# A change to a kernel

A Trainium2 kernel in Tile for eight cores. Each change is traced through the code before it is run; then its result is given, and at the end why.

## The inputs

From the reference program:

~~~python
kernel_name = 'mk_macaron_d1_jaxref_r8_6e2d94'
~~~

The reference program's inputs, by name, type and shape, before any split over the cores:

~~~text
L0_attn_x: bfloat16 [1, 2048, 128]
L0_attn_norm1_w: bfloat16 [128]
L0_attn_norm1_b: bfloat16 [128]
L0_attn_norm2_w: bfloat16 [128]
L0_attn_norm2_b: bfloat16 [128]
L0_attn_wq: bfloat16 [128, 128]
L0_attn_wk: bfloat16 [128, 128]
L0_attn_wv: bfloat16 [128, 128]
L0_attn_wo: bfloat16 [128, 128]
L0_attn_w1: bfloat16 [512, 128]
L0_attn_b1: bfloat16 [512]
L0_attn_w2: bfloat16 [128, 512]
L0_attn_b2: bfloat16 [128]
L0_attn_ls1: bfloat16 [128]
L0_attn_ls2: bfloat16 [128]
L0_ffn_Wr: bfloat16 [128, 8]
L0_ffn_Wu: bfloat16 [7, 128, 512]
L0_ffn_Wg: bfloat16 [7, 128, 512]
L0_ffn_Wd: bfloat16 [7, 512, 128]
L0_ffn_Wu_s: bfloat16 [128, 512]
L0_ffn_Wg_s: bfloat16 [128, 512]
L0_ffn_Wd_s: bfloat16 [512, 128]
~~~

## The kernel

This version passes the check below. Parts that the changes do not touch are left out, as marked.

~~~python
import numpy as np
import concourse.bass as bass
import concourse.tile as tile
from concourse import mybir
from concourse.kernels.custom_comms.mesh import tile_mesh_allgather_device
F = mybir.dt.float32
B = mybir.dt.bfloat16
H = mybir.dt.float16
I32 = mybir.dt.int32
ACT = mybir.ActivationFunctionType
OP = mybir.AluOpType
AX = mybir.AxisListType
EPS = 1e-5
WINDOW = 125
CAP = 64
NS = 7 * CAP
RT8 = float(np.sqrt(8.0))
def input_shard_spec():
    return {"L0_attn_x": (None, ("core_a", "core_b", "hbm"), None)}
def _consts():
    import ml_dtypes
    i = np.arange(128)
# ... lines 23 to 25 left out
    for e in range(128):
        j = e % 8
        if j < 4:
            rm[e + 4, e] = -1.0
        else:
            rm[e - 4, e] = 1.0
    own = ((i[None, :] - i[:, None] >= 0) & (i[None, :] - i[:, None] < WINDOW)).astype(np.float64)
    prev = ((i[None, :] + 128 - i[:, None]) < WINDOW).astype(np.float64)
    hd = i // 8
    before = (hd // 4) * 4 + (hd % 4 + 3) % 4
# ... lines 36 to 46 left out
    for c in range(8):
        t = np.arange(256) + c * 256
        f = t[None, :] * inv[i % 4][:, None]
        fh = (t[None, 0:128] - 128) * inv[i % 4][:, None]
        tabh[c] = np.concatenate([np.cos(fh), np.sin(fh)], 1)
        tab[c, :, 0:256] = np.cos(f)
        tab[c, :, 256:512] = np.sin(f)
        tab[c, :, 512:640] = prev * (1.0 if c > 0 else 0.0)
        tab[c, :, 640:642] = 1.0 if c > 0 else 0.0
    return c1, c2, cf, tab.astype(np.float16), tabh.astype(np.float16)
class K:
    pass
def rsqrt(k, out, v, eps):
    k.nc.vector.tensor_scalar(out, v, eps, None, OP.add)
    k.nc.gpsimd.tensor_tensor(out, out, k.mhalf[:, 0:out.shape[1]], OP.pow)
def early_stats(k, src):
    nc = k.nc
    nc.vector.bn_stats(k.st[:, 1, :], src[:, 1, :])
    nc.vector.bn_aggr(k.mv[:, 1, :], k.st[:, 1, :])
    rsqrt(k, k.r[:, 1:2], k.mv[:, 1, 1:2], EPS)
class Warm:
    def __init__(self, k):
        self.k, self.t = k, k.pp.tile([128, 512], F, name="warm", tag="a")
    def __call__(self, n):
        for _ in range(n):
            self.k.nc.tensor.matmul(self.t[:, 0:128], lhsT=self.k.ones[:], rhs=self.k.ones[:], start=True, stop=True)
class Acc:
    def __init__(self, nc):
        self.nc, self.start = nc, True
    def __call__(self, out, lhsT, rhs, stop=False):
        self.nc.tensor.matmul(out, lhsT=lhsT, rhs=rhs, start=self.start, stop=stop, skip_group_check=True)
        self.start = False
def moe(k, src, last, hooks, warm):
    nc, tc, wp, pp, dp = k.nc, k.tc, k.wp, k.pp, k.dp
    sfx = "_m2" if last else "_m1"
    def hook(n):
        if n in hooks:
            hooks[n]()
    st, mv, r = k.st, k.mv, k.r
    z = dp.tile([128, 2, 128], B, name="z" + sfx)
    m = dp.tile([128, 2], F, name="m" + sfx)
    mb = m[:].unsqueeze(2).broadcast_to([128, 2, 8])
    oh = dp.tile([128, 2, 8], B, name="oh" + sfx)
    def stats(b):
        nc.vector.bn_stats(st[:, b, :], src[:, b, :])
        nc.vector.bn_aggr(mv[:, b, :], st[:, b, :])
    def onehot():
        nc.vector.reduce_max(m[:], L[:], axis=AX.X)
        nc.vector.tensor_tensor(oh[:], L[:], mb, OP.is_ge)
    def zb(b):
        nc.vector.tensor_scalar(z[:, b, :], src[:, b, :], mv[:, b, 0:1], r[:, b:b + 1], OP.subtract, OP.mult)
        nc.tensor.transpose(zp[:, b * 128:(b + 1) * 128], z[:, b, :], k.ident)
    zp = pp.tile([128, 256], B, name="zp", tag="b")
    R = pp.tile([128, 2, 8], F, name="R", tag="b")
    nc.tensor.matmul(R[:], lhsT=k.ones[0:1, :], rhs=k.base[0:1, 0:2, :], start=True, stop=False)
    if last:
        L = k.L
        onehot()
        k.late_x2()
        nc.vector.bn_stats(st[:, 0, :], src[:, 0, :])
    else:
        tp = pp.tile([128, 256], B, name="tpb", tag="b")
        xT = dp.tile([128, 256], B, name="xTb")
        for b in range(2):
            nc.tensor.transpose(tp[:, b * 128:(b + 1) * 128], src[:, b, :], k.ident)
        warm(4)
        stats(0)
        stats(1)
        rsqrt(k, r[:], mv[:, :, 1], EPS)
        hook("router")
        nc.vector.tensor_copy(xT[:], tp[:])
        L = pp.tile([128, 2, 8], F, name="L", tag="b")
        for b in range(2):
            nc.tensor.matmul(L[:, b, :], lhsT=xT[:, b * 128:(b + 1) * 128], rhs=k.Wr_hi[:], start=True, stop=False)
            nc.tensor.matmul(L[:, b, :], lhsT=xT[:, b * 128:(b + 1) * 128], rhs=k.Wr_lo[:], start=False, stop=True)
        warm(3)
        onehot()
    nc.tensor.matmul(R[:], lhsT=k.ustrict, rhs=oh[:], start=False, stop=False)
    nc.tensor.matmul(R[:, 1, :], lhsT=k.ones[:], rhs=oh[:, 0, :], start=False, stop=True)
    warm(11 if last else 3)
    sl = dp.tile([128, 2, 8], F, name="sl" + sfx)
    slot = dp.tile([128, 2], F, name="slot" + sfx)
    ta = dp.tile([128, 2, 8], F, name="ta" + sfx)
    tb = dp.tile([128, 2, 8], F, name="tb" + sfx)
    P = dp.tile([128, 2, NS], B, name="P" + sfx)
    slot_h = dp.tile([128, 2], H, name="sloth" + sfx)
    zT = dp.tile([128, 256], B, name="zT" + sfx)
    srow = pp.tile([128, 256], F, name="srow", tag="b")
    xg = [pp.tile([128, w], F, name="xg", tag="b") for w in (4 * CAP, 3 * CAP)]
    xs = dp.tile([128, NS], B, name="xs" + sfx)
    def pm(lo, hi):
        for b in range(2):
            nc.vector.tensor_scalar(P[:, b, lo:hi], k.iota_h[:, lo:hi], slot[:, b:b + 1], None, OP.is_equal)
    def gather(i):
        lo, hi = ((0, 4 * CAP), (4 * CAP, NS))[i]
        for b in range(2):
            nc.tensor.matmul(xg[i][:], lhsT=z[:, b, :], rhs=P[:, b, lo:hi], start=(b == 0), stop=(b == 1))
    if last:
        nc.vector.tensor_tensor(sl[:], oh[:], R[:], OP.mult)
        nc.vector.bn_aggr(mv[:, 0, :], st[:, 0, :])
        nc.vector.tensor_reduce(slot[:], sl[:], axis=AX.X, op=OP.add)
        rsqrt(k, r[:, 0:1], mv[:, 0, 1:2], EPS)
        nc.vector.tensor_tensor(ta[:], mb, L[:], OP.subtract)
        zb(1)
        warm(4)
        pm(0, 4 * CAP)
        zb(0)
    else:
        zb(0)
        nc.vector.tensor_tensor(sl[:], oh[:], R[:], OP.mult)
        zb(1)
        warm(4)
        nc.vector.tensor_reduce(slot[:], sl[:], axis=AX.X, op=OP.add)
        nc.vector.tensor_tensor(ta[:], mb, L[:], OP.subtract)
        pm(0, 4 * CAP)
    nc.scalar.copy(zT[:], zp[:])
    gather(0)
    pm(4 * CAP, NS)
    gather(1)
    nc.vector.tensor_copy(slot_h[:], slot[:])
    nc.gpsimd.tensor_tensor(ta[:], ta[:], r[:].unsqueeze(2).broadcast_to([128, 2, 8]), OP.mult)
    nc.scalar.copy(xs[:, 0:4 * CAP], xg[0][:])
    nc.scalar.activation(tb[:], ta[:], ACT.Tanh, scale=0.5)
    nc.vector.tensor_copy(xs[:, 4 * CAP:], xg[1][:])
    hs = dp.tile([128, 4, 256], B, name="hs" + sfx)
    tiles = {}
    def shA(cc):
        ag, au = tiles["s", cc] = [pp.tile([128, 512], F, name="a", tag="a") for _ in range(2)]
        for a, W in ((ag, k.Wg_s), (au, k.Wu_s)):
            for c in range(2):
                nc.tensor.matmul(a[:, c * 256:(c + 1) * 256], lhsT=W[:, 2 * cc + c::4], rhs=zT[:], start=True, stop=True)
    def shS(cc):
        ag, au = tiles["s", cc]
        s = dp.tile([128, 512], B, name="s" + sfx, tag="s", bufs=3)
        nc.scalar.activation(s[:], ag[:], ACT.Silu)
        nc.vector.scalar_tensor_tensor(hs[:, 2 * cc:2 * cc + 2, :].rearrange("p c t -> p (c t)"), s[:], 0.5, au[:], OP.mult, OP.mult)
    shA(0)
    nc.gpsimd.tensor_scalar(ta[:], tb[:], 1.0, None, OP.add)
    nc.gpsimd.tensor_scalar(tb[:], tb[:], -1.0, 1.0, OP.mult, OP.add)
    nc.vector.reciprocal(ta[:], ta[:])
    nc.gpsimd.tensor_tensor(ta[:], ta[:], tb[:], OP.mult)
    shS(0)
    shA(1)
    for b in range(2):
        nc.tensor.matmul(srow[:, b * 128:(b + 1) * 128], lhsT=slot_h[:, b:b + 1].broadcast_to([128, 128]), rhs=k.ident, start=True, stop=True)
    p = dp.tile([128, 2], F, name="p" + sfx)
    nc.vector.tensor_reduce(p[:], ta[:], axis=AX.X, op=OP.add)
    ph = dp.tile([128, 2], H, name="ph" + sfx)
# ... lines 195 to 197 left out
    srow_h = dp.tile([128, 256], H, name="srowh" + sfx)
    nc.scalar.copy(srow_h[:], srow[:])
    PT = dp.tile([128, 4, 256], B, name="PT" + sfx)
    tok = (lambda b: slice(b, None, 2)) if last else (lambda b: slice(b * 128, (b + 1) * 128))
    y = dp.tile([128, 4, 128], B, name="y" + sfx)
    ps = dp.tile([128, 4], F, name="psl" + sfx)
    pq = pp.tile([128, 4], F, name="pq", tag="b")
    yp = pp.tile([128, 4, 128], F, name="yp", tag="b")
    acc = pp.tile([128, 2, 128], F, name="acc", tag="b")
    add = Acc(nc)
    hts = {}
    NE = (2, 2, 2, 1)
    if last:
        k.oh2 = oh
    else:
        k.oh1 = oh
    def eA(g):
        ag, au = tiles["e", g] = [pp.tile([128, 512], F, name="a", tag="a") for _ in range(2)]
        for a, W in ((ag, k.Wg), (au, k.Wu)):
            for i in range(NE[g]):
                e = 2 * g + i
                for c in range(4):
                    o = (i * 4 + c) * CAP
                    nc.tensor.matmul(a[:, o:o + CAP], lhsT=W[:, e, c::4], rhs=xs[:, e * CAP:(e + 1) * CAP], start=True, stop=True)
    def eS(g):
        (ag, au), w = tiles["e", g], NE[g] * CAP
        s = dp.tile([128, 512], B, name="s" + sfx, tag="s", bufs=3)
        nc.scalar.activation(s[:, 0:4 * w], ag[:, 0:4 * w], ACT.Silu)
        h = hts[g] = dp.tile([128, 512], B, name="h" + sfx, tag="h", bufs=3)
        nc.vector.tensor_tensor(h[:, 0:4 * w], s[:, 0:4 * w], au[:, 0:4 * w], OP.mult)
    def eD(g):
        for i in range(NE[g]):
            for c in range(4):
                o = (i * 4 + c) * CAP
                nc.tensor.matmul(yp[i * CAP:(i + 1) * CAP, g, :], lhsT=hts[g][:, o:o + CAP], rhs=k.Wd[:, 2 * g + i, c, :], start=(c == 0), stop=(c == 3))
    def eY(g):
        w = NE[g] * CAP
        nc.scalar.activation(y[0:w, g, :], yp[0:w, g, :], ACT.Copy, scale=ps[0:w, g:g + 1])
    def eC(g):
        w = NE[g] * CAP
        for b in range(2):
            add(acc[:, b, :], PT[0:w, g, tok(b)], y[0:w, g, :], stop=(g == 3))
    def ePT(g):
        w = NE[g] * CAP
        eng = nc.gpsimd if g else nc.vector
        eng.tensor_scalar(PT[0:w, g, :], srow_h[0:w, :], float(g * 128), k.iota_p[0:w, 0:1], OP.subtract, OP.is_equal)
    eA(0)
    for gg in range(4):
# ... lines 246 to 261 left out
    eY(0)
    if last:
        for b in range(2):
            for q in range(2):
                add(acc[64 * q:64 * q + 64, b, :], k.ident_f[:, b::2], src[:, q, :])
        eA(3)
        eD(1)
# ... lines 269 to 271 left out
        flags(k)
    else:
        add(acc[:], k.ident, src[:])
        hook("prep")
        eD(1)
# ... lines 277 to 286 left out
    eC(3)
    return acc
def flags(k):
    nc, dp = k.nc, k.dp
    cnt = k.pp.tile([128, 48], F, name="cnt", tag="b")
    nc.tensor.matmul(cnt[:], lhsT=k.ones[0:1, :], rhs=k.lim[:], start=True, stop=False)
    for i, oh in enumerate((k.oh1, k.oh2)):
        for b in range(2):
            nc.tensor.matmul(cnt[:, 8 * i:8 * i + 8], lhsT=k.ones[:], rhs=oh[:, b, :], start=False, stop=False)
    nc.tensor.matmul(cnt[:, 16:48], lhsT=k.ones[:], rhs=k.bad, start=False, stop=True)
    fl = dp.tile([128, 2], F, name="fl")
    flb = dp.tile([128, 2], B, name="flb")
    nc.vector.tensor_reduce(fl[:, 0:1], cnt[:, 0:16], axis=AX.X, op=OP.add)
    nc.vector.reduce_max(fl[:, 1:2], cnt[:], axis=AX.X)
    nc.vector.tensor_scalar(flb[:], fl[:, 0:1].broadcast_to([128, 2]), float(512 - 2 * (7 * CAP + 4096)), fl[:, 1:2], OP.subtract, OP.max)
    tile_mesh_allgather_device(k.tc, k.flx[:], flb[:], "R p f -> S p R f", replica_groups=[list(range(8))])
def attention(k, x1, hooks):
    nc, tc, wp, pp, dp = k.nc, k.tc, k.wp, k.pp, k.dp
    warm = Warm(k)
    st = dp.tile([128, 2, 6], F, name="sta")
    mv = dp.tile([128, 2, 2], F, name="mva")
    for b in range(2):
        nc.vector.bn_stats(st[:, b, :], x1[:, b, :])
    for b in range(2):
        nc.vector.bn_aggr(mv[:, b, :], st[:, b, :])
    r1 = dp.tile([128, 2], F, name="r1")
    r12 = dp.tile([128, 2], F, name="r12")
    rsqrt(k, r12[:], mv[:, :, 1], EPS * EPS / (1.0 + EPS))
    rsqrt(k, r1[:], mv[:, :, 1], EPS)
    x1s = dp.tile([128, 2, 128], F, name="x1s")
    nc.vector.tensor_copy(x1s[:], x1[:])
    hooks["weights"]()
    hooks["ffn_w1"]()
    warm(2)
    zh = dp.tile([128, 2, 128], B, name="zh")
    zhp = pp.tile([128, 256], B, name="zhp", tag="b")
    hT = dp.tile([128, 256], B, name="hT")
    for b in range(2):
        nc.vector.tensor_scalar(zh[:, b, :], x1[:, b, :], mv[:, b, 0:1], r12[:, b:b + 1], OP.subtract, OP.mult)
        nc.tensor.transpose(zhp[:, b * 128:(b + 1) * 128], zh[:, b, :], k.ident)
    hooks["ffn_w2"]()
    nc.vector.tensor_scalar(hT[:], zhp[:], k.vec[:, 0:1], k.vec[:, 1:2], OP.mult, OP.add)
    zr = dp.tile([128, 2, 128], F, name="zr")
    raw = pp.tile([128, 2, 256], F, name="raw", tag="b")
    rot = pp.tile([128, 2, 256], F, name="rot", tag="b")
# ... lines 332 to 334 left out
    vp = pp.tile([128, 2, 128], F, name="vp", tag="b")
# ... lines 336 to 338 left out
    sq = dp.tile([128, 2, 256], B, name="sq")
    trot = dp.tile([128, 2, 256], B, name="trot")
    traw = dp.tile([128, 2, 256], B, name="traw")
    kqr = dp.tile([128, 2, 256], B, name="kqr")
    kr, qr = kqr[:, 0, :], kqr[:, 1, :]
    kmx = dp.tile([128, 2], F, name="kmx")
    kq = dp.tile([128, 2], F, name="kq")
# ... lines 346 to 349 left out
    nc.vector.tensor_copy(k.hflag[:], k.tab[:, 640:641])
    nc.gpsimd.tensor_scalar(k.qmaskh[:], k.qmask, k.hflag[:, 0:1], None, OP.mult)
    knqn = pp.tile([128, 2, 2, 128], F, name="knqn", tag="b")
    kn, qn = knqn[:, 0], knqn[:, 1]
    nc.tensor.matmul(knqn[:], lhsT=k.bdrot, rhs=sq[:], start=True, stop=True)
    nc.scalar.copy(hx[:, 128:256], vp[:, 1, :])
    warm(8)
    nc.vector.tensor_tensor(traw[:], raw[:], cos, OP.mult)
    nc.vector.reduce_max(kmx[:], kn, axis=AX.X)
# ... lines 359 to 361 left out
    km = dp.tile([128, 4, 3, 128], B, name="km")
    va = dp.tile([128, 3, 16, 9], B, name="va")
    nc.gpsimd.memset(va[:, :, :, 8:9], 1.0)
    qm = dp.tile([128, 2, 2, 128], B, name="qm")
    bnd = dp.tile([128, 2, 128], F, name="bnd")
    def shift_a(qb):
        nc.scalar.activation(bnd[:, qb, :], qn[:, qb, :], ACT.Ln, scale=kq[:, qb:qb + 1], bias=k.tiny[:, 0:1])
        nc.scalar.activation(bnd[:, qb, :], bnd[:, qb, :], ACT.Exp, scale=0.5)
    def shift_b(qb, q, eng):
        eng.tensor_scalar(qm[:, qb, q, :], qr[:, qb * 128:qb * 128 + 128], (k.meven, k.modd)[q], (k.codd, k.ceven)[q], OP.mult, OP.add)
    def shift_c(qb):
        for q, mk in ((0, k.nodd), (1, k.neven)):
            nc.vector.scalar_tensor_tensor(qm[:, qb, q, :], bnd[:, qb, :], mk, qm[:, qb, q, :], OP.mult, OP.add)
    kr2 = kr.rearrange("p (b t) -> p b t", b=2)
    def qmk(j):
        j = j % 4
        return k.qmask[:, j:j + 1]
    shift_a(1)
    shift_b(1, 0, nc.gpsimd)
    shift_b(1, 1, nc.vector)
    nc.vector.tensor_scalar(km[:, 0, 1:3, :], kr2, qmk(0), qmk(1), OP.mult, OP.add)
# ... lines 383 to 385 left out
    shift_c(1)
    nc.gpsimd.tensor_copy(hx[:, 256:257], kmx[:, 1:2])
    nc.gpsimd.tensor_copy(hx[:, 0:128], kr[:, 128:256])
    nc.vector.tensor_copy(va[:, 1:3, :, 0:8], vp[:].rearrange("p b (h d) -> p b h d", d=8))
    with tc.collective(replica_groups=[list(range(8))], shared_outs=[k.every[:]], sems=1) as cc:
        (recv,) = cc.sems
        cc.remote_dma_broadcast_einops(k.every[:], hx[:], remote_sem=recv, repeat="R p f -> S p R f")
        for q in range(2):
            shift_b(0, q, nc.gpsimd)
        cc.wait_inc(recv, 16, acquire=[k.every[:]])
    halo = lambda a, b: k.every[:, bass.ds(k.hslot, 1), a:b].rearrange("p a f -> p (a f)")
    nc.gpsimd.tensor_scalar(kq[:, 0:1], halo(256, 257), k.hflag[:, 0:1], kmx[:, 0:1], OP.mult, OP.max)
    for j in range(4):
        nc.gpsimd.tensor_scalar(km[:, j, 0, :], halo(0, 128), k.qmaskh[:, j:j + 1], qmk(j + 1), OP.mult, OP.add)
    nc.gpsimd.tensor_copy(va[:, 0, :, 0:8], halo(128, 256).rearrange("p (h d) -> p h d", d=8))
    for b in (1, 0):
        nc.gpsimd.tensor_scalar(zr[:, b, :], x1s[:, b, :], mv[:, b, 0:1], r1[:, b:b + 1], OP.subtract, OP.mult)
    for b in (1, 0):
        nc.gpsimd.tensor_tensor(x1s[:, b, :], x1s[:, b, :], k.b2bc[:], OP.add)
    xb = dp.tile([128, 2, 128], F, name="xb")
    h2T = dp.tile([128, 2, 128], B, name="h2T")
    chunks = [(qb, kb, g) for qb, kb in ((1, 1), (1, 2), (0, 1), (0, 0)) for g in range(4)]
    sc, Pt, ops, opa = {}, {}, {}, {}
    def cS(c):
        for i in range(2):
            sc[c + i] = pp.tile([128, 512], F, name="s", tag="a")
        for j in range(4):
            for i in range(2):
                qb, kb, g = chunks[c + i]
                nc.tensor.matmul(sc[c + i][:, j * 128:(j + 1) * 128], lhsT=km[32 * g:32 * g + 32, j, kb, :],
                                 rhs=qm[32 * g:32 * g + 32, qb, j % 2, :], start=True, stop=True)
    def cE(c):
        P = Pt[c] = dp.tile([128, 4, 128], B, name="Pa", tag="Pa", bufs=8)
        nc.scalar.activation(P[:].rearrange("p h q -> p (h q)"), sc[c][:], ACT.Exp, scale=1.0 / RT8)
    def cM(c):
        qb, kb, g = chunks[c]
        mask = k.own if kb == qb + 1 else (k.tab[:, 512:640] if qb == 0 else k.prev)
        nc.vector.tensor_tensor(Pt[c][:], Pt[c][:], mask.unsqueeze(1).broadcast_to([128, 4, 128]), OP.mult)
    def cV(c):
        qb, kb, g = chunks[c]
        if qb not in ops:
            ops[qb] = pp.tile([128, 16, 9], F, name="op", tag="b")
            opa[qb] = Acc(nc)
        for h in range(4):
            opa[qb](ops[qb][:, g * 4 + h, :], Pt[c][:, h, :], va[:, kb, g * 4 + h, :], stop=(c % 8 >= 4))
    rd = dp.tile([128, 2, 16], F, name="rd")
    bad = dp.tile([128, 2, 16], B, name="bad")
    k.bad = bad[:].rearrange("p a b -> p (a b)")
    o = dp.tile([128, 2, 128], B, name="o")
    oT = dp.tile([128, 2, 128], B, name="oT")
    st2 = dp.tile([128, 2, 6], F, name="st2")
    mv2 = dp.tile([128, 2, 2], F, name="mv2")
    rb = dp.tile([128, 2], F, name="rb")
    zb = dp.tile([128, 2, 128], B, name="zb")
    fps, fos = {}, {}
    xbT = dp.tile([128, 2, 128], F, name="xbT")
    def t1(qb):
        op = ops[qb]
        nc.vector.reciprocal(rd[:, qb, :], op[:, :, 8])
        nc.gpsimd.tensor_scalar(bad[:, qb, :], rd[:, qb, :], 1e30, None, OP.is_gt)
        nc.vector.tensor_tensor(o[:, qb, :].rearrange("p (h d) -> p h d", d=8), op[:, :, 0:8], rd[:, qb, :].unsqueeze(2).broadcast_to([128, 16, 8]), OP.mult)
    aos = {}
    def t2a(qb):
        ao = aos[qb] = pp.tile([128, 128], F, name="ao", tag="b")
        nc.tensor.matmul(ao[:], lhsT=k.ident_f[:], rhs=zr[:, qb, :], start=True, stop=False)
    def t2(qb):
        oTp = pp.tile([128, 128], B, name="oTp", tag="b")
        nc.tensor.transpose(oTp[:], o[:, qb, :], k.ident)
        nc.vector.tensor_copy(oT[:, qb, :], oTp[:])
        nc.tensor.matmul(aos[qb][:], lhsT=oT[:, qb, :], rhs=k.woT[:], start=False, stop=True)
    def t3(qb):
        ao = aos[qb]
        nc.vector.bn_stats(st2[:, qb, :], ao[:])
        nc.vector.bn_aggr(mv2[:, qb, :], st2[:, qb, :])
        rsqrt(k, rb[:, qb:qb + 1], mv2[:, qb, 1:2], EPS)
        nc.vector.tensor_tensor(xb[:, qb, :], x1s[:, qb, :], ao[:], OP.add)
    def t4(qb):
        nc.vector.tensor_scalar(zb[:, qb, :], aos[qb][:], mv2[:, qb, 0:1], rb[:, qb:qb + 1], OP.subtract, OP.mult)
        zbp = pp.tile([128, 128], B, name="zbp", tag="b")
        nc.tensor.transpose(zbp[:], zb[:, qb, :], k.ident)
        return zbp
    def t4b(qb):
        fp = fps[qb] = pp.tile([128, 4, 128], F, name="fp", tag="a")
        fadd = fps[qb, 0] = Acc(nc)
        for c in range(4):
            fadd(fp[:, c, :], k.b1row[0:1, c::4], k.ones[0:1, :])
    def t5(qb, zbp):
        nc.vector.tensor_scalar(h2T[:, qb, :], zbp[:], k.vec[:, 2:3], k.vec[:, 3:4], OP.mult, OP.add)
        for c in range(4):
            fps[qb, 0](fps[qb][:, c, :], k.w1T[:, c, :], h2T[:, qb, :], stop=True)
    def t6a(qb):
        xbp = pp.tile([128, 128], F, name="xbp", tag="b")
        nc.tensor.transpose(xbp[:], xb[:, qb, :], k.ident_f[:])
        return xbp
    def t6b(qb, xbp):
        nc.vector.tensor_copy(xbT[:, qb, :], xbp[:])
    def t6(qb):
        t6b(qb, t6a(qb))
    cS(0)
    cS(2)
    def step(c):
        if c == 3:
            hooks["router2"]()
        elif c == 9:
            t1(1)
            t2a(1)
        elif c == 12:
            t2(1)
        elif c == 14:
            t2a(0)
    for c in range(16):
        cE(c)
        if c == 3:
            nc.scalar.activation(bnd[:, 0, :], qn[:, 0, :], ACT.Ln, scale=kq[:, 0:1], bias=k.tiny[:, 0:1])
        if c == 4:
            nc.scalar.activation(bnd[:, 0, :], bnd[:, 0, :], ACT.Exp, scale=0.5)
        if c == 15:
            nc.scalar.preload_act_table(ACT.Gelu)
        if c == 5:
            shift_c(0)
        cM(c)
        if c > 1:
            cV(c - 2)
        if c % 2 == 1 and c + 3 < 16:
            cS(c + 3)
        step(c)
    cV(14)
    cV(15)
    t3(1)
    t4b(1)
    t1(0)
    zbp = t4(1)
    t2(0)
    xbp = t6a(1)
    t5(1, zbp)
    fT = dp.tile([128, 2, 4, 128], B, name="fT")
    nc.scalar.activation(fT[:, 1], fps[1][:], ACT.Gelu)
    warm = Warm(k)
    t3(0)
    t6b(1, xbp)
    t4b(0)
    warm(4)
    x2 = dp.tile([128, 2, 128], F, name="x2")
    k.L = pp.tile([128, 2, 8], F, name="L2", tag="b")
    def f0(qb):
        fo = fos[qb] = pp.tile([128, 128], F, name="fo", tag="b")
        nc.tensor.matmul(k.L[:, qb, :], lhsT=xbT[:, qb, :], rhs=k.Wr_c[:], start=True, stop=False)
    def f1(qb):
        fo = fos[qb]
        for c in range(4):
            nc.tensor.matmul(k.L[:, qb, :], lhsT=fT[:, qb, c, :], rhs=k.w2r[:, c, :], start=False, stop=(c == 3))
        for c in range(4):
            nc.tensor.matmul(fo[:], lhsT=fT[:, qb, c, :], rhs=k.w2T[:, c, :], start=(c == 0), stop=(c == 3))
    f0(1)
    zbp = t4(0)
    xbp = t6a(0)
    f1(1)
    t5(0, zbp)
    nc.vector.tensor_tensor(x2[:, 1, :], fos[1][:], xb[:, 1, :], OP.add)
    t6b(0, xbp)
    f0(0)
    warm(3)
    nc.scalar.activation(fT[:, 0], fps[0][:], ACT.Gelu)
    nc.scalar.preload_act_table(ACT.Silu)
    k.pre(x2)
    f1(0)
    k.late_x2 = lambda: nc.vector.tensor_tensor(x2[:, 0, :], fos[0][:], xb[:, 0, :], OP.add)
    return x2, warm
def dense_moe(k, src, nb, dst):
    nc, pp, dp = k.nc, k.pp, k.dp
    def tile(shape, dt, name):
        return dp.tile(shape, dt, name="dm_" + name, tag="dm_" + name, bufs=1)
    for b in range(nb):
        x = src[:, b, :]
        st, mv, r = tile([128, 6], F, "st"), tile([128, 2], F, "mv"), tile([128, 1], F, "r")
        nc.vector.bn_stats(st[:], x)
        nc.vector.bn_aggr(mv[:], st[:])
        rsqrt(k, r[:], mv[:, 1:2], EPS)
        tp = pp.tile([128, 128], F, name="dm_tp", tag="b")
        nc.tensor.transpose(tp[:], x, k.ident_f[:])
        xT = tile([128, 128], F, "xT")
        nc.vector.tensor_copy(xT[:], tp[:])
        L = pp.tile([128, 8], F, name="dm_L", tag="b")
        nc.tensor.matmul(L[:], lhsT=xT[:], rhs=k.Wr_c[:], start=True, stop=True)
        m, oh, ta, tb, p = tile([128, 1], F, "m"), tile([128, 8], F, "oh"), tile([128, 8], F, "ta"), tile([128, 8], F, "tb"), tile([128, 1], F, "p")
        nc.vector.reduce_max(m[:], L[:], axis=AX.X)
        nc.vector.tensor_tensor(oh[:], L[:], m[:].broadcast_to([128, 8]), OP.is_ge)
        nc.vector.tensor_tensor(oh[:], oh[:], k.first[:], OP.mult)
        nc.vector.reduce_max(p[:], oh[:], axis=AX.X)
        nc.vector.tensor_tensor(oh[:], k.first[:], p[:].broadcast_to([128, 8]), OP.is_equal)
        nc.vector.tensor_tensor(ta[:], m[:].broadcast_to([128, 8]), L[:], OP.subtract)
        nc.vector.tensor_scalar(ta[:], ta[:], r[:, 0:1], None, OP.mult)
        nc.scalar.activation(tb[:], ta[:], ACT.Tanh, scale=0.5)
        nc.vector.tensor_scalar(ta[:], tb[:], 1.0, None, OP.add)
        nc.vector.reciprocal(ta[:], ta[:])
        nc.vector.tensor_scalar(tb[:], tb[:], -1.0, 1.0, OP.mult, OP.add)
        nc.vector.tensor_tensor(ta[:], ta[:], tb[:], OP.mult)
        nc.vector.tensor_reduce(p[:], ta[:], axis=AX.X, op=OP.add)
        nc.vector.reciprocal(p[:], p[:])
        nc.vector.tensor_scalar(oh[:], oh[:], p[:, 0:1], None, OP.mult)
        z = tile([128, 128], B, "z")
        nc.vector.tensor_scalar(z[:], x, mv[:, 0:1], r[:, 0:1], OP.subtract, OP.mult)
        zp = pp.tile([128, 128], B, name="dm_zp", tag="b")
        nc.tensor.transpose(zp[:], z[:], k.ident)
        zT = tile([128, 128], B, "zT")
        nc.vector.tensor_copy(zT[:], zp[:])
        nc.vector.tensor_copy(dst[:, b, :], x)
        for e in range(8):
            up, gp = (pp.tile([128, 512], F, name="dm_a", tag="a") for _ in range(2))
            for t, W in ((gp, k.Wg_s[:] if e == 7 else k.Wg[:, e, :]), (up, k.Wu_s[:] if e == 7 else k.Wu[:, e, :])):
                for c in range(4):
                    nc.tensor.matmul(t[:, c * 128:(c + 1) * 128], lhsT=W[:, c::4], rhs=zT[:], start=True, stop=True)
            s, h = tile([128, 512], B, "s"), tile([128, 512], B, "h")
            nc.scalar.activation(s[:], gp[:], ACT.Silu)
            nc.vector.tensor_tensor(h[:], s[:], up[:], OP.mult)
            yp = pp.tile([128, 128], F, name="dm_y", tag="b")
            for c in range(4):
                nc.tensor.matmul(yp[:], lhsT=h[:, c * 128:(c + 1) * 128], rhs=k.Wd_s[:, c, :] if e == 7 else k.Wd[:, e, c, :], start=(c == 0), stop=(c == 3))
            nc.vector.scalar_tensor_tensor(dst[:, b, :], yp[:], 0.5 if e == 7 else oh[:, e:e + 1], dst[:, b, :], OP.mult, OP.add)
def slow_path(k, xt, xo):
    nc, pp, dp = k.nc, k.pp, k.dp
    def tile(shape, dt, name, bufs=1):
        return dp.tile(shape, dt, name="sl_" + name, tag="sl_" + name, bufs=bufs)
    xf = tile([128, 3, 128], F, "xf")
    x1 = tile([128, 3, 128], F, "x1")
    tile_mesh_allgather_device(k.tc, k.every_x[:], xt[:, 1, :], "R p f -> S p R f", replica_groups=[list(range(8))])
    nc.gpsimd.tensor_copy(xf[:, 0, :], k.every_x[:, bass.ds(k.hslot, 1), :].rearrange("p a f -> p (a f)"))
    nc.vector.tensor_copy(xf[:, 1:3, :], xt[:])
    dense_moe(k, xf, 3, x1)
    st, mv, r1, r12 = tile([128, 3, 6], F, "st"), tile([128, 3, 2], F, "mv"), tile([128, 3], F, "r1"), tile([128, 3], F, "r12")
    hp = pp.tile([128, 384], B, name="sl_hp", tag="b")
    zh, hT = tile([128, 128], B, "zh", 2), tile([128, 384], B, "hT")
    for b in range(3):
        nc.vector.bn_stats(st[:, b, :], x1[:, b, :])
        nc.vector.bn_aggr(mv[:, b, :], st[:, b, :])
        rsqrt(k, r12[:, b:b + 1], mv[:, b, 1:2], EPS * EPS / (1.0 + EPS))
        rsqrt(k, r1[:, b:b + 1], mv[:, b, 1:2], EPS)
        nc.vector.tensor_scalar(zh[:], x1[:, b, :], mv[:, b, 0:1], r12[:, b:b + 1], OP.subtract, OP.mult)
        nc.tensor.transpose(hp[:, b * 128:(b + 1) * 128], zh[:], k.ident)
    nc.vector.tensor_scalar(hT[:], hp[:], k.vec[:, 0:1], k.vec[:, 1:2], OP.mult, OP.add)
    rope = tile([128, 2, 384], B, "rope")
    t0, t1 = tile([128, 384], F, "t0"), tile([128, 384], F, "t1")
    for q, w in ((0, k.wkT), (1, k.wqT)):
        for i, t in ((0, t0), (1, t1)):
            ps = pp.tile([128, 384], F, name="sl_p", tag="b")
# ... lines 631 to 634 left out
    vp = pp.tile([128, 3, 128], F, name="sl_v", tag="b")
# ... lines 636 to 642 left out
    add = tile([128, 2, 256], F, "add")
    pm = tile([128, 128], B, "pm")
    nc.vector.tensor_copy(pm[:], k.tab[:, 512:640])
    for qb in range(2):
        mp = pp.tile([128, 256], B, name="sl_m", tag="b")
        nc.tensor.transpose(mp[:, 0:128], pm[:] if qb == 0 else k.prev, k.ident)
        nc.tensor.transpose(mp[:, 128:256], k.own, k.ident)
        nc.vector.tensor_scalar(add[:, qb, :], mp[:], -1.0, 1e30, OP.add, OP.mult)
    x2 = tile([128, 2, 128], F, "x2")
    for qb in range(2):
        o = tile([128, 128], B, "o")
        for h in range(16):
            g, j = h // 4, h % 4
            s = pp.tile([128, 256], F, name="sl_s", tag="a")
# ... lines 657 to 663 left out
            tp = pp.tile([128, 256], B, name="sl_t", tag="b")
            PT = tile([128, 256], B, "PT")
# ... lines 666 to 668 left out
            op = pp.tile([128, 8], F, name="sl_o", tag="b")
# ... lines 670 to 672 left out
        tp = pp.tile([128, 128], B, name="sl_t2", tag="b")
# ... lines 674 to 676 left out
        ao = pp.tile([128, 128], F, name="sl_ao", tag="b")
        nc.tensor.matmul(ao[:], lhsT=oT[:], rhs=k.woT[:], start=True, stop=True)
        b1, zb, h2 = tile([128, 128], F, "b1"), tile([128, 128], B, "zb"), tile([128, 128], B, "h2")
        st2, mv2, rb = tile([128, 6], F, "st2"), tile([128, 2], F, "mv2"), tile([128, 1], F, "rb")
        nc.vector.tensor_scalar(b1[:], x1[:, qb + 1, :], mv[:, qb + 1, 0:1], r1[:, qb + 1:qb + 2], OP.subtract, OP.mult)
        nc.vector.tensor_tensor(b1[:], b1[:], ao[:], OP.add)
        nc.vector.bn_stats(st2[:], b1[:])
        nc.vector.bn_aggr(mv2[:], st2[:])
        rsqrt(k, rb[:], mv2[:, 1:2], EPS)
        nc.vector.tensor_scalar(zb[:], b1[:], mv2[:, 0:1], rb[:, 0:1], OP.subtract, OP.mult)
        nc.tensor.transpose(tp[:], zb[:], k.ident)
        nc.vector.tensor_scalar(h2[:], tp[:], k.vec[:, 2:3], k.vec[:, 3:4], OP.mult, OP.add)
        fp = pp.tile([128, 4, 128], F, name="sl_fp", tag="b")
        fT = tile([128, 4, 128], B, "fT")
        for c in range(4):
            nc.tensor.matmul(fp[:, c, :], lhsT=k.w1T[:, c, :], rhs=h2[:], start=True, stop=False)
            nc.tensor.matmul(fp[:, c, :], lhsT=k.b1row[0:1, c::4], rhs=k.ones[0:1, :], start=False, stop=True)
        nc.scalar.activation(fT[:], fp[:], ACT.Gelu)
        fo = pp.tile([128, 128], F, name="sl_fo", tag="b")
        for c in range(4):
            nc.tensor.matmul(fo[:], lhsT=fT[:, c, :], rhs=k.w2T[:, c, :], start=(c == 0), stop=False)
        nc.tensor.matmul(fo[:], lhsT=k.ones[0:1, :], rhs=k.b2s[0:1, :], start=False, stop=True)
        nc.vector.tensor_tensor(b1[:], b1[:], x1[:, qb + 1, :], OP.add)
        nc.vector.tensor_tensor(x2[:, qb, :], b1[:], fo[:], OP.add)
    x3 = tile([128, 2, 128], F, "x3")
    dense_moe(k, x2, 2, x3)
    for b in range(2):
        for q in range(2):
            yp = pp.tile([64, 128], F, name="sl_y", tag="b")
            nc.tensor.matmul(yp[:], lhsT=k.ident_f[:, b::2], rhs=x3[:, q, :], start=True, stop=True)
            nc.vector.tensor_copy(xo[64 * q:64 * q + 64, b, :], yp[:])
def kernel(tc, ins, outs):
# ... lines 709 to 719 left out
    with tc.sbuf_pool(name="w", bufs=1) as wp, tc.sbuf_pool(name="d", bufs=1) as dp, tc.psum_pool(name="ps", bufs=1) as pp0, \
            tc.manual_schedule(engines={nc.tensor.engine, nc.vector.engine, nc.scalar.engine, nc.gpsimd.engine}):
        k.wp, k.dp = wp, dp
        class PP:
            def tile(self, shape, dt, name, tag):
                return pp0.tile(shape, dt, name=name, tag=tag, bufs=4)
        k.pp = pp = PP()
        xt = wp.tile([128, 2, 128], B, name="xt")
        nc.sync.dma_start(out=xt[:], in_=i_["x"][0].rearrange("(b p) d -> p b d", p=128))
        c1t = wp.tile([128, 256], B, name="c1t")
        nc.scalar.dma_start(out=c1t[:], in_=c1_d[:])
        k.ident, k.ustrict = c1t[:, 0:128], c1t[:, 128:256]
        Wr = wp.tile([128, 8], B, name="Wr")
        nc.sync.dma_start(out=Wr[:], in_=i_["Wr"])
        k.Wu_s = wp.tile([128, 512], B, name="Wu_s")
        k.Wg_s = wp.tile([128, 512], B, name="Wg_s")
        k.Wd_s = wp.tile([128, 4, 128], B, name="Wd_s")
# ... lines 737 to 739 left out
        cft = wp.tile([128, 12], F, name="cft")
        nc.gpsimd.dma_start(out=cft[:], in_=cf_d[:])
        k.iota_p, k.qmask, k.meven, k.modd = cft[:, 0:1], cft[:, 1:5], cft[:, 5:6], cft[:, 6:7]
        k.ceven, k.codd, k.neven, k.nodd, k.tiny = (cft[:, 7 + j:8 + j] for j in range(5))
        vrow = wp.tile([6, 128], B, name="vrow")
        k.b1row = wp.tile([1, 512], B, name="b1row")
        br = wp.tile([1, 2, 128], B, name="br")
        k.Wu = wp.tile([128, 7, 512], B, name="Wu")
        k.Wg = wp.tile([128, 7, 512], B, name="Wg")
        k.Wd = wp.tile([128, 7, 4, 128], B, name="Wd")
        k.tab = wp.tile([128, 642], H, name="tab")
        c2t = wp.tile([128, 512], B, name="c2t")
        k.rm2, k.own, k.prev, k.bdrot = c2t[:, 0:128], c2t[:, 128:256], c2t[:, 256:384], c2t[:, 384:512]
        wsm = {n: wp.tile([128, 128], B, name=n + "_sb") for n in ("wk", "wq", "wv", "wo")}
        w1s = wp.tile([128, 4, 128], B, name="w1s")
        w2s = wp.tile([128, 512], B, name="w2s")
        def load_experts(lo, hi):
            nc.sync.dma_start(out=k.Wg[:, lo:hi, :], in_=i_["Wg"][lo:hi].rearrange("e p f -> p e f"))
            small()
            nc.sync.dma_start(out=k.Wu[:, lo:hi, :], in_=i_["Wu"][lo:hi].rearrange("e p f -> p e f"))
            small()
            nc.sync.dma_start(out=k.Wd[:, lo:hi, :, :], in_=i_["Wd"][lo:hi].rearrange("e (p c) d -> p e c d", c=4))
            small()
        smalls = [(vrow[j:j + 1, :], n) for j, n in enumerate(["norm1_w", "norm1_b", "norm2_w", "norm2_b", "ls1", "ls2"])]
        smalls += [(k.b1row[:], "b1"), (br[:, 0, :], "b2"), (br[:, 1, :], "ls2")]
        def small():
            if smalls:
                dst, n = smalls.pop(0)
                nc.sync.dma_start(out=dst, in_=i_[n].unsqueeze(0))
# ... lines 769 to 781 left out
        k.tabh = wp.tile([128, 256], H, name="tabh")
        nc.sync.dma_start(out=k.tabh[:], in_=tabh_d[bass.ds(pid, 1), :, :].rearrange("a p f -> (a p) f"))
        gpid = nc.gpsimd.partition_id()
        k.hslot = nc.gpsimd.snap((gpid + 7) % 8)
        k.ones = wp.tile([128, 128], B, name="ones")
        nc.vector.memset(k.ones[:], 1.0)
        k.first = wp.tile([128, 8], F, name="first")
        for e in range(8):
            nc.vector.memset(k.first[:, e:e + 1], float(8 - e))
        k.mhalf = wp.tile([128, 2], F, name="mhalf")
        nc.vector.memset(k.mhalf[:], -0.5)
        mcol = wp.tile([128, 128], B, name="mcol")
        nc.vector.memset(mcol[:], 1.0 / 128.0)
        k.base = wp.tile([1, 2, 8], B, name="base")
        for e in range(8):
            nc.vector.memset(k.base[:, :, e:e + 1], float(CAP * e) if e < 7 else 16384.0)
        k.iota_h = wp.tile([128, NS], H, name="iota_h")
        nc.gpsimd.iota(k.iota_h[:], pattern=[[1, NS]], base=0, channel_multiplier=0, allow_small_or_imprecise_dtypes=True)
        warm = Warm(k)
        warm(18)
        wm = pp.tile([128, 8], F, name="wm", tag="b")
        nc.tensor.matmul(wm[:], lhsT=mcol[:], rhs=Wr[:], start=True, stop=True)
        k.Wr_c = wp.tile([128, 8], F, name="Wr_c")
        k.Wr_hi = wp.tile([128, 8], B, name="Wr_hi")
        k.Wr_lo = wp.tile([128, 8], B, name="Wr_lo")
        k.ident_f = wp.tile([128, 128], F, name="ident_f")
        k.vec = wp.tile([128, 6], F, name="vec")
        k.wkT = wp.tile([128, 256], B, name="wkT")
        k.wqT = wp.tile([128, 256], B, name="wqT")
        k.wvT = wp.tile([128, 128], B, name="wvT")
        k.woT = wp.tile([128, 128], B, name="woT")
        k.w1T = wp.tile([128, 4, 128], B, name="w1T")
        k.w2T = wp.tile([128, 4, 128], B, name="w2T")
        k.w2r = wp.tile([128, 4, 8], B, name="w2r")
        k.b2s = wp.tile([1, 128], B, name="b2s")
        k.hx = wp.tile([128, 258], B, name="hx")
        k.every = wp.tile([128, 8, 258], B, name="every_h")
        k.qmaskh = wp.tile([128, 4], F, name="qmaskh")
        k.every_x = wp.tile([128, 8, 128], B, name="every_x")
        k.hflag = wp.tile([128, 1], F, name="hflag")
        k.b2bc = wp.tile([128, 128], F, name="b2bc")
        w2x = wp.tile([128, 512], B, name="w2x")
        wos = wp.tile([128, 128], B, name="wos")
        def router():
            nc.vector.tensor_tensor(k.Wr_c[:], Wr[:], wm[:], OP.subtract)
            nc.vector.tensor_copy(k.Wr_hi[:], k.Wr_c[:])
            nc.vector.tensor_tensor(k.Wr_lo[:], k.Wr_c[:], k.Wr_hi[:], OP.subtract)
        def prep():
            vp_ = pp.tile([128, 6], B, name="vecp", tag="b")
            nc.tensor.transpose(vp_[:], vrow[:], k.ident[0:6, 0:6])
            nc.vector.tensor_copy(k.vec[:], vp_[:])
            nc.vector.tensor_scalar(k.vec[:, 0:1], k.vec[:, 0:1], float((1.0 + EPS) ** -0.5), None, OP.mult)
            nc.gpsimd.tensor_copy(k.ident_f[:], k.ident)
            nc.gpsimd.memset(k.hx[:, 256:258], 0.0)
            nc.gpsimd.tensor_tensor(k.b2s[:], br[:, 0, :], br[:, 1, :], OP.mult)
            b2p = pp.tile([128, 128], F, name="b2p", tag="b")
            nc.tensor.matmul(b2p[:], lhsT=k.ones[0:1, :], rhs=k.b2s[:], start=True, stop=True)
            nc.scalar.copy(k.b2bc[:], b2p[:])
        def weights():
            for n, dst in (("wk", k.wkT), ("wq", k.wqT)):
                t = pp.tile([128, 256], F, name="wtp", tag="b")
                nc.tensor.matmul(t[:, 0:128], lhsT=wsm[n][:], rhs=k.ident, start=True, stop=True)
                nc.tensor.matmul(t[:, 128:256], lhsT=wsm[n][:], rhs=k.rm2, start=True, stop=True)
                nc.scalar.copy(dst[:], t[:])
            t = pp.tile([128, 128], B, name="wtp2", tag="b")
            nc.tensor.transpose(t[:], wsm["wv"][:], k.ident)
            nc.scalar.copy(k.wvT[:], t[:])
            nc.scalar.preload_act_table_set("natural_log_exp_and_others")
            nc.vector.tensor_scalar(w2x[:], w2s[:], k.vec[:, 5:6], None, OP.mult)
            nc.vector.tensor_scalar(wos[:], wsm["wo"][:], k.vec[:, 4:5], None, OP.mult)
        def ffn_w1():
            t = pp.tile([128, 4, 128], B, name="wtp3", tag="b")
            for c in range(4):
                nc.tensor.transpose(t[:, c, :], w1s[:, c, :], k.ident)
            nc.scalar.copy(k.w1T[:], t[:])
        def ffn_w2():
            t = pp.tile([128, 5, 128], B, name="wtp4", tag="b")
            for c in range(4):
                nc.tensor.transpose(t[:, c, :], w2x[:, c::4], k.ident)
            nc.tensor.transpose(t[:, 4, :], wos[:], k.ident)
            nc.scalar.copy(k.w2T[:], t[:, 0:4, :])
            nc.scalar.copy(k.woT[:], t[:, 4, :])
        def router2():
            t = pp.tile([128, 4, 8], F, name="w2rp", tag="b")
            for c in range(4):
                nc.tensor.matmul(t[:, c, :], lhsT=w2x[:, c::4], rhs=k.Wr_hi[:], start=True, stop=False)
                nc.tensor.matmul(t[:, c, :], lhsT=w2x[:, c::4], rhs=k.Wr_lo[:], start=False, stop=True)
            nc.vector.tensor_copy(k.w2r[:], t[:])
        def ln_tiles(sfx):
            k.st = dp.tile([128, 2, 6], F, name="st" + sfx)
            k.mv = dp.tile([128, 2, 2], F, name="mv" + sfx)
            k.r = dp.tile([128, 2], F, name="r" + sfx)
        def pre(x2):
            ln_tiles("_m2")
            early_stats(k, x2)
        k.pre = pre
        ln_tiles("_m1")
        k.lim = wp.tile([1, 48], B, name="lim")
        nc.gpsimd.memset(k.lim[:], 0.0)
        nc.gpsimd.memset(k.lim[:, 0:16], float(-CAP))
        nc.gpsimd.memset(k.lim[:, 7:16:8], -4096.0)
        k.flx = wp.tile([128, 8, 2], B, name="flx")
        k.xo = wp.tile([128, 256], B, name="xob")
        x1 = moe(k, xt, False, {"router": router, "prep": prep}, warm)
        x2, warm = attention(k, x1, {"weights": weights, "ffn_w1": ffn_w1, "ffn_w2": ffn_w2, "router2": router2})
        acc = moe(k, x2, True, {}, warm)
        fm = wp.tile([1, 1], F, name="fm")
        fi = wp.tile([1, 1], I32, name="fi")
        nc.vector.reduce_max(fm[:], k.flx[0:1], axis=AX.XY)
# ... lines 891 to 893 left out
        every = wp.tile([128, 8, 256], B, name="every")
        def exchange():
            tile_mesh_allgather_device(tc, every[:], xo[:], "R p f -> S p R f", replica_groups=[list(range(8))])
            nc.sync.dma_start(out=out[0].rearrange("(r p b) d -> p r (b d)", p=128, b=2), in_=every[:])
# ... lines 898 to 903 left out
~~~

## The check

Each version is built for the chip and then run in the instruction-level simulator with its race detector on. The run must end, and the outputs must be finite and agree with the reference within bounds. A version can fail by a data race, a semaphore race, a deadlock, NaN or inf, wrong values, a read of memory that it has not written, or a refusal by the build. The simulator fills memory that was never written with NaN and refuses most reads of bytes that still belong to an earlier tile. Tile gives a tile its slot at its first write; tiles of one tag take their slots in the order in which the code first writes them, while other ready work may be reordered; a deadlock over slots is found when the kernel is built.

## Change 1, to the kernel above

~~~diff
--- before.py
+++ after.py
@@ -61,7 +61,7 @@
     k.nc.gpsimd.tensor_tensor(out, out, k.mhalf[:, 0:out.shape[1]], OP.pow)
 def early_stats(k, src):
     nc = k.nc
-    nc.vector.bn_stats(k.st[:, 1, :], src[:, 1, :])
+    nc.vector.bn_stats(k.st[:, 1, :], src)
     nc.vector.bn_aggr(k.mv[:, 1, :], k.st[:, 1, :])
     rsqrt(k, k.r[:, 1:2], k.mv[:, 1, 1:2], EPS)
 class Warm:
@@ -93,8 +93,9 @@
     def onehot():
         nc.vector.reduce_max(m[:], L[:], axis=AX.X)
         nc.vector.tensor_tensor(oh[:], L[:], mb, OP.is_ge)
-    def zb(b):
-        nc.vector.tensor_scalar(z[:, b, :], src[:, b, :], mv[:, b, 0:1], r[:, b:b + 1], OP.subtract, OP.mult)
+    def zn(b):
+        nc.vector.tensor_scalar(z[:, b, :], k.x2p[b] if last else src[:, b, :], mv[:, b, 0:1], r[:, b:b + 1], OP.subtract, OP.mult)
+    def zt(b):
         nc.tensor.transpose(zp[:, b * 128:(b + 1) * 128], z[:, b, :], k.ident)
     zp = pp.tile([128, 256], B, name="zp", tag="b")
     R = pp.tile([128, 2, 8], F, name="R", tag="b")
@@ -102,8 +103,8 @@
     if last:
         L = k.L
         onehot()
-        k.late_x2()
-        nc.vector.bn_stats(st[:, 0, :], src[:, 0, :])
+        zn(1)
+        nc.vector.bn_stats(st[:, 0, :], k.x2p[0])
     else:
         tp = pp.tile([128, 256], B, name="tpb", tag="b")
         xT = dp.tile([128, 256], B, name="xTb")
@@ -147,14 +148,17 @@
         nc.vector.tensor_reduce(slot[:], sl[:], axis=AX.X, op=OP.add)
         rsqrt(k, r[:, 0:1], mv[:, 0, 1:2], EPS)
         nc.vector.tensor_tensor(ta[:], mb, L[:], OP.subtract)
-        zb(1)
+        zt(1)
         warm(4)
         pm(0, 4 * CAP)
-        zb(0)
+        zn(0)
+        zt(0)
     else:
-        zb(0)
+        zn(0)
+        zt(0)
         nc.vector.tensor_tensor(sl[:], oh[:], R[:], OP.mult)
-        zb(1)
+        zn(1)
+        zt(1)
         warm(4)
         nc.vector.tensor_reduce(slot[:], sl[:], axis=AX.X, op=OP.add)
         nc.vector.tensor_tensor(ta[:], mb, L[:], OP.subtract)
@@ -166,6 +170,9 @@
     nc.vector.tensor_copy(slot_h[:], slot[:])
     nc.gpsimd.tensor_tensor(ta[:], ta[:], r[:].unsqueeze(2).broadcast_to([128, 2, 8]), OP.mult)
     nc.scalar.copy(xs[:, 0:4 * CAP], xg[0][:])
+    if last:
+        for b in range(2):
+            nc.scalar.copy(src[:, b, :], k.x2p[b])
     nc.scalar.activation(tb[:], ta[:], ACT.Tanh, scale=0.5)
     nc.vector.tensor_copy(xs[:, 4 * CAP:], xg[1][:])
     hs = dp.tile([128, 4, 256], B, name="hs" + sfx)
@@ -400,8 +407,6 @@
     nc.gpsimd.tensor_copy(va[:, 0, :, 0:8], halo(128, 256).rearrange("p (h d) -> p h d", d=8))
     for b in (1, 0):
         nc.gpsimd.tensor_scalar(zr[:, b, :], x1s[:, b, :], mv[:, b, 0:1], r1[:, b:b + 1], OP.subtract, OP.mult)
-    for b in (1, 0):
-        nc.gpsimd.tensor_tensor(x1s[:, b, :], x1s[:, b, :], k.b2bc[:], OP.add)
     xb = dp.tile([128, 2, 128], F, name="xb")
     h2T = dp.tile([128, 2, 128], B, name="h2T")
     chunks = [(qb, kb, g) for qb, kb in ((1, 1), (1, 2), (0, 1), (0, 0)) for g in range(4)]
@@ -448,9 +453,11 @@
     def t2a(qb):
         ao = aos[qb] = pp.tile([128, 128], F, name="ao", tag="b")
         nc.tensor.matmul(ao[:], lhsT=k.ident_f[:], rhs=zr[:, qb, :], start=True, stop=False)
-    def t2(qb):
+    def t2p(qb):
         oTp = pp.tile([128, 128], B, name="oTp", tag="b")
         nc.tensor.transpose(oTp[:], o[:, qb, :], k.ident)
+        return oTp
+    def t2(qb, oTp):
         nc.vector.tensor_copy(oT[:, qb, :], oTp[:])
         nc.tensor.matmul(aos[qb][:], lhsT=oT[:, qb, :], rhs=k.woT[:], start=False, stop=True)
     def t3(qb):
@@ -486,11 +493,13 @@
     def step(c):
         if c == 3:
             hooks["router2"]()
+            for b in (1, 0):
+                nc.gpsimd.tensor_tensor(x1s[:, b, :], x1s[:, b, :], k.b2bc[:], OP.add)
         elif c == 9:
             t1(1)
             t2a(1)
         elif c == 12:
-            t2(1)
+            t2(1, t2p(1))
         elif c == 14:
             t2a(0)
     for c in range(16):
@@ -514,8 +523,9 @@
     t3(1)
     t4b(1)
     t1(0)
+    oTp = t2p(0)
     zbp = t4(1)
-    t2(0)
+    t2(0, oTp)
     xbp = t6a(1)
     t5(1, zbp)
     fT = dp.tile([128, 2, 4, 128], B, name="fT")
@@ -529,27 +539,27 @@
     k.L = pp.tile([128, 2, 8], F, name="L2", tag="b")
     def f0(qb):
         fo = fos[qb] = pp.tile([128, 128], F, name="fo", tag="b")
+        nc.tensor.matmul(fo[:], lhsT=k.ident_f[:], rhs=xb[:, qb, :], start=True, stop=False)
         nc.tensor.matmul(k.L[:, qb, :], lhsT=xbT[:, qb, :], rhs=k.Wr_c[:], start=True, stop=False)
     def f1(qb):
         fo = fos[qb]
         for c in range(4):
             nc.tensor.matmul(k.L[:, qb, :], lhsT=fT[:, qb, c, :], rhs=k.w2r[:, c, :], start=False, stop=(c == 3))
         for c in range(4):
-            nc.tensor.matmul(fo[:], lhsT=fT[:, qb, c, :], rhs=k.w2T[:, c, :], start=(c == 0), stop=(c == 3))
+            nc.tensor.matmul(fo[:], lhsT=fT[:, qb, c, :], rhs=k.w2T[:, c, :], start=False, stop=(c == 3))
     f0(1)
     zbp = t4(0)
     xbp = t6a(0)
     f1(1)
     t5(0, zbp)
-    nc.vector.tensor_tensor(x2[:, 1, :], fos[1][:], xb[:, 1, :], OP.add)
     t6b(0, xbp)
     f0(0)
-    warm(3)
+    warm(1)
     nc.scalar.activation(fT[:, 0], fps[0][:], ACT.Gelu)
     nc.scalar.preload_act_table(ACT.Silu)
-    k.pre(x2)
+    k.x2p = [fos[0][:], fos[1][:]]
+    k.pre()
     f1(0)
-    k.late_x2 = lambda: nc.vector.tensor_tensor(x2[:, 0, :], fos[0][:], xb[:, 0, :], OP.add)
     return x2, warm
 def dense_moe(k, src, nb, dst):
     nc, pp, dp = k.nc, k.pp, k.dp
@@ -834,9 +844,6 @@
             nc.gpsimd.tensor_copy(k.ident_f[:], k.ident)
             nc.gpsimd.memset(k.hx[:, 256:258], 0.0)
             nc.gpsimd.tensor_tensor(k.b2s[:], br[:, 0, :], br[:, 1, :], OP.mult)
-            b2p = pp.tile([128, 128], F, name="b2p", tag="b")
-            nc.tensor.matmul(b2p[:], lhsT=k.ones[0:1, :], rhs=k.b2s[:], start=True, stop=True)
-            nc.scalar.copy(k.b2bc[:], b2p[:])
         def weights():
             for n, dst in (("wk", k.wkT), ("wq", k.wqT)):
                 t = pp.tile([128, 256], F, name="wtp", tag="b")
@@ -867,13 +874,16 @@
                 nc.tensor.matmul(t[:, c, :], lhsT=w2x[:, c::4], rhs=k.Wr_hi[:], start=True, stop=False)
                 nc.tensor.matmul(t[:, c, :], lhsT=w2x[:, c::4], rhs=k.Wr_lo[:], start=False, stop=True)
             nc.vector.tensor_copy(k.w2r[:], t[:])
+            b2p = pp.tile([128, 128], F, name="b2p", tag="b")
+            nc.tensor.matmul(b2p[:], lhsT=k.ones[0:1, :], rhs=k.b2s[:], start=True, stop=True)
+            nc.vector.tensor_copy(k.b2bc[:], b2p[:])
         def ln_tiles(sfx):
             k.st = dp.tile([128, 2, 6], F, name="st" + sfx)
             k.mv = dp.tile([128, 2, 2], F, name="mv" + sfx)
             k.r = dp.tile([128, 2], F, name="r" + sfx)
-        def pre(x2):
+        def pre():
             ln_tiles("_m2")
-            early_stats(k, x2)
+            early_stats(k, k.x2p[1])
         k.pre = pre
         ln_tiles("_m1")
         k.lim = wp.tile([1, 48], B, name="lim")
~~~

### Trace

1. The hunks, in order.
   - `early_stats`: `bn_stats` reads `src` itself.
   - `zb` becomes `zn` (VectorE normalise) and `zt` (transpose into `zp`). For `last`, `zn` reads `k.x2p[b]`.
   - Last-branch head: `late_x2` goes, `zn(1)` comes, and `bn_stats` reads `k.x2p[0]`.
   - The two branch bodies use the split halves.
   - After the `xs` copy, two ScalarE copies write `src` (x2) from `k.x2p`.
   - The `x1s += k.b2bc` pair moves to `step(3)`.
   - `t2` splits into `t2p` and `t2`, and `t2p(0)` goes ahead of `t4(1)`.
   - `f0` opens `fo` with `ident_f @ xb`; `f1` continues with `start=False`; the VectorE additions into x2 go; `warm(3)` becomes `warm(1)`.
   - `k.x2p` is set before `k.pre()`, which loses its argument.
   - The `b2p` matmul and copy move from `prep` to `router2`, the copy now on VectorE.

2. Names and shapes. `k.x2p = [fos[0][:], fos[1][:]]` is set before `k.pre()`. Both entries exist, because `f0(1)` and `f0(0)` ran earlier in the code. Each is [128,128] fp32 in PSUM, 512 bytes per partition, inside one bank. `early_stats(k, k.x2p[1])` gives `bn_stats` the same shape as `src[:, 1, :]`. The printed `late_x2` call is gone along with its definition.

3. Operand legality. `zn(1)` reads one PSUM tensor, with `mv` and `r` as pointer scalars in SBUF. The Trainium skill's PSUM page limits a VectorE instruction to one PSUM tensor input and excludes pointer scalars from the count. ScalarE and VectorE may both read PSUM, and no GpSimd instruction gained a PSUM operand: `x1s` and `k.b2bc` are SBUF. Legal.

4. Does `fo` accumulate correctly? `fo` starts with `rhs=xb[:, qb, :], start=True`, then four `w2T` matmuls with `start=False` and `stop` at c=3. The result is xb + FFN, which is what the removed addition gave. Between them the L2 matmul with `start=True` clears bits, but L2 is another tile and so another bank. The Trainium skill's PSUM page confines that clearing to the output's own bank. Within L2, `f1(1)` finishes column block 1 before `f0(0)` issues `start=True` on block 0, so no open group loses its bits. The fp32 start followed by bf16 matmuls matches the arithmetic of `ao`, and each output is fp32 in PSUM.

5. `b2bc` ordering. Writer: VectorE copy at c=3, from `b2p`, whose inputs are `k.ones` and `k.b2s` (GpSimd, in `prep`). Reader: the two GpSimd additions, emitted after `router2()` in the same step. `zr` reads `x1s` before them on GpSimd, and Tile orders the overwrite by dependency. `t3(1)`, the first reader of the sum, comes after the loop. Could GpSimd block something? VectorE up to c=3 needs only earlier GpSimd results, and the addition comes after every halo instruction. The later GpSimd work (`bad` at c=9) can follow. No cycle. The printed slow path uses `k.b2s`, not `b2bc`; some of its lines are left out.

6. Tag "b" at c=3, four slots. `raw`, `rot` and `vp` have their printed reads before the chunk loop. `knqn` is still live, with its last printed read the Ln of `qn[:, 0, :]`, emitted at c=3 before `router2`. `ops[1]` was first written at c=2 by `cV(0)`. Adding `w2rp` and `b2p` makes 4 of 4, and the last two are freed by VectorE copies that follow at once. At c=10 `ops[0]` joins `ao1`; at c=12 `oTp` comes and goes; at c=14 `ao0` joins. The count stays at 4 or below.

7. Tag "b" across the loop tail.
   - `t2p(0)`: `ao1`, `ao0`, `ops[0]`, `oTp0` = 4. `t1(0)` then frees `ops[0]`.
   - `t4(1)`: `zbp1` takes that space, and its VectorE read is the last of `ao1`.
   - PE order is oTp transpose, zbp transpose, `woT` matmul. VectorE order is `o`, `zb[1]`, `oT` copy. Each PE entry needs only an earlier VectorE entry, so the crossing is acyclic.
   - `xbp1` takes a slot freed by `ao1` or `oTp0`.

8. Tag "b" in the FFN. At `f0(1)`, `zbp1` and `xbp1` have been read by `t5(1)` and `t6b(1)`; `ao0`, `fo1`, `L2` hold 3. `t4(0)` adds `zbp0` for 4, after the VectorE read that ends `ao0`. `xbp0` takes that slot: `fo1, L2, zbp0, xbp0`. `f0(0)` needs a slot for `fo0`: `t5(0)` reads `zbp0` and `t6b(0)` reads `xbp0`, both earlier in VectorE order and neither waiting on `fo0`. Closed with `fo1, L2, fo0`. Strict slot rotation would hand `fo0` the slot of `fo1`, but slots come from a free pool, so that does not apply.

9. The tightest place, the second `moe`. `R` makes `fo1, L2, fo0, R` = 4 of 4, and `zp`, first written by `zt(1)`, needs one of these slots. Can one be freed without `zp`? VectorE runs `onehot`, `zn(1)`, `bn_stats`, then `sl = oh*R` (last read of R), and `ta = mb - L` (last read of L), none of which needs `zp`. R's matmuls and `warm(11)` are ahead of `zt(1)` on PE. So `zp` gets one slot and `xg[0]` the other.

10. `xg[1]` is next, with `fo1, fo0, zp, xg0` held. `nc.scalar.copy(zT[:], zp[:])` comes before the `xs` copy on ScalarE and needs only `zt(0)`, which needs `zn(0)`; that needs `r[:, 0]`, made before. It frees `zp`, so `gather(1)` proceeds. `srow` after `shA(1)` needs another: the `xs` copy frees `xg0`, and the two `src` copies free both `fo` tiles. These ScalarE copies wait only on earlier PE and VectorE work. Then `srow, pq, yp, acc` are 4, with the `fo` tiles gone.

11. Is x2 written before it is read? The normalisation and statistics now read `k.x2p`. The printed reads of `src` in the last call are the `add(acc[64 * q:...], ..., src[:, q, :])` matmuls, emitted well after the ScalarE copies, so the dependency is recorded. Lines 246 to 261 are left out, but they also follow the copies. VectorE and ScalarE reads of one `fo` bank meet in program order, and Tile serialises two engines on one bank.

12. Values of the stats. `mv[:, 1]` and `r[:, 1]` come from `k.pre()` after `f1(1)`; `zn(1)` uses them. `bn_stats` of `fo0` follows `f1(0)`. `z[:, 0]` waits for the new `r[:, 0]`. In the first `moe`, each `zn/zt` pair reproduces the old `zb`. Tag "a" gains no tile; only warm-up counts change.

13. Weighing: no fault found. The riskiest access is the first write of `zp` with both `fo` banks still held; it closes on `nc.vector.tensor_tensor(sl[:], oh[:], R[:], OP.mult)` and the `ta` subtraction, with `xg[1]` closing on the `zT` copy. The remaining doubt is a deadlock over slots through unseen lines. The forecast is a pass.

Verdict before the run: it passes the check (chance of passing: 89 in 100).

### Result

The version passed the check.

## Why change 1 passed

A near version read memory that it had not written, or went out of bounds:

~~~text
concourse.bass_interp.WorkerFailure: Worker process crashed during simulation: 1 (exit code 1), 2 (exit code 1), 3 (exit code 1), 4 (exit code 1), 5 (exit code 1), 6 (exit code 1), 7 (exit code 1), 8 (exit code 1)
Worker 1 raised RuntimeError: Attempt to read data for sbuf tensor b2bc_234 (id: 52) accessed memory that's uninitialized
(The other workers' errors are in this exception's `raised`, and on stderr.)
~~~

From that version to this one:

~~~diff
--- before.py
+++ after.py
@@ -408,6 +408,4 @@
     for b in (1, 0):
         nc.gpsimd.tensor_scalar(zr[:, b, :], x1s[:, b, :], mv[:, b, 0:1], r1[:, b:b + 1], OP.subtract, OP.mult)
-    for b in (1, 0):
-        nc.gpsimd.tensor_tensor(x1s[:, b, :], x1s[:, b, :], k.b2bc[:], OP.add)
     xb = dp.tile([128, 2, 128], F, name="xb")
     h2T = dp.tile([128, 2, 128], B, name="h2T")
@@ -496,4 +494,6 @@
         if c == 3:
             hooks["router2"]()
+            for b in (1, 0):
+                nc.gpsimd.tensor_tensor(x1s[:, b, :], x1s[:, b, :], k.b2bc[:], OP.add)
         elif c == 9:
             t1(1)
~~~

The easiest break is the bias row `k.b2bc`. The change moves its only printed writer out of `prep`, which runs in the first `moe`, into `router2`, which runs at `c == 3` of the chunk loop: `nc.vector.tensor_copy(k.b2bc[:], b2p[:])`. Its printed readers, `nc.gpsimd.tensor_tensor(x1s[:, b, :], x1s[:, b, :], k.b2bc[:], OP.add)`, must move behind that copy. Here they stand directly after `hooks["router2"]()`, so Tile records a read after a write and the add waits for the copy.

The near version moved the writer but left the adds before the chunk loop. No earlier write existed to depend on, and its message names `b2bc_234` as uninitialized. The two versions differ only in that place, so the pair is pinned. The rule comes from the code and the message: a read's dependency on a write is drawn only to a write that the code issues earlier.

The late place is still early enough: `t3(1)`, the first reader of the sum, follows the loop, and `zr` takes `x1s` before the add on GpSimd.

The slots also hold. With `fo1`, `L2`, `fo0` and `R` in tag "b", the last reads of `R` and `L` (`sl`, `ta`) need no `zp`, and the `zT` copy frees `zp` for `xg[1]`.

On a chip. No chip run of this version is shown, and a pass in the simulator leaves that open.

The trace in hindsight. The forecast was right. Step 5 decided it: it names the VectorE writer at `c == 3` and the adds emitted after `router2()`; the near version had that writer but lacked that place for the adds. The closing step ranked `zp` as riskiest instead; steps 9 and 10 close that soundly.

Step 7 is false in "`t1(0)` then frees `ops[0]`" and its count of 4: `t1(0)` is issued before `t2p(0)`, whose transpose reads the `o` that the last read of `ops[0]` produced, so `ao1`, `ao0` and `oTp0` make 3 live tiles. Step 8 miscounts in the same way in "adds `zbp0` for 4": the read that ends `ao0` produces the `zb` that the transpose into `zbp0` reads, so `fo1`, `L2` and `zbp0` make 3, and the 4 comes only with `xbp0`. Both conclusions stand.

Step 11 touched left-out lines, as it said. The pass settles the doubt about a slot deadlock through unseen lines in the build.

To carry over. When a change moves the write of a buffer to a later hook, find each read of that buffer and check that the code issues it after the new write; Tile orders a read only behind writes already issued.
